# A change to a kernel

A Trainium2 kernel in raw Bass. Each change is traced through the code before it is run; then its result is given, and at the end why.

## The inputs

From the reference program:

~~~python
kernel_name = 'mk_adj_resnorm_d2_adj_r2_7dd7e8'
~~~

The reference program's inputs, by name, type and shape:

~~~text
x: float32 [64, 128, 128]
adj: float32 [64, 128, 128]
nodemask: float32 [64, 128]
L0_gnn_W1: float32 [5, 128, 256]
L0_gnn_b1: float32 [5, 256]
L0_gnn_W2: float32 [5, 256, 128]
L0_gnn_b2: float32 [5, 128]
L0_gnn_fusion_w: float32 [5]
L1_gnn_weight: float32 [5, 128, 128]
L1_gnn_w_ih: float32 [384, 128]
L1_gnn_w_hh: float32 [384, 128]
L1_gnn_b_ih: float32 [384]
L1_gnn_b_hh: float32 [384]
~~~

## The kernel

This version passes the check below. Parts that the changes do not touch are left out, as marked.

~~~python
import concourse.bass as bass
from concourse import mybir
from contextlib import ExitStack
B, N, D = 64, 128, 128
GROUPS = [list(range(25)), [0, 1, 2, 3, 4, 5, 6, 7, 8], [0, 9, 10, 11, 12, 13, 14],
          [6, 7, 8, 12, 13, 14], [3, 4, 5, 9, 10, 11]]
NG = len(GROUPS)
FN = 25
NP = 32
PACK = 128 // NP
HID = 256
HC = HID // 128
LAYERS = 5
GATES = 3 * D
EPS = 1e-5
CB = 16
CHUNKS = B // CB
SB = 4
SLOTS = CB // SB
# ... lines 20 to 22 left out
TILES = [(0, 4, b) for b in range(0, CB, 4)] + [(1, 8, 0), (1, 8, 8)] + [(g, 16, 0) for g in (2, 3, 4)]
NT = len(TILES)
ROWS = [len(GROUPS[g]) * k for g, k, _ in TILES]
TA = [t for t in range(NT) if TILES[t][0] == 0]
TB = [t for t in range(NT) if TILES[t][0] != 0]
OFF = {}
for half in (TA, TB):
    at = 0
    for t in half:
        OFF[t] = at
        at += ROWS[t]
COLS_A, COLS_B = sum(ROWS[t] for t in TA), sum(ROWS[t] for t in TB)
# ... lines 35 to 57 left out
class Plan:
    ADJ, Y, HA, HB, SA, SB, OA, OB, GATHER, BACK, REST = 2, 3, 4, 5, 6, 7, 7, 8, 9, 10, (12, 13)
# ... lines 60 to 65 left out
HALVES = (range(SB // 2), range(SB // 2, SB))
EVERY = range(SB)
# ... lines 68 to 74 stand in the diff
    c = next_chunk(w)
    return None if c is None or w.i not in Plan.STATS1 else c * SLOTS + Plan.STATS1[w.i]
def apply1(w):
    c = w.sg if w.i < 2 else w.sg + 1
    return [] if c == 0 or c >= CHUNKS else [(c * SLOTS + j, HALVES[h]) for j, h in Plan.APPLY1.get(w.i, [])]
def stats2(w):
    return None if w.sg == 0 or w.i not in Plan.STATS2 else (w.sg - 1) * SLOTS + Plan.STATS2[w.i]
def apply2(w):
    return [] if w.sg == 0 else [((w.sg - 1) * SLOTS + j, HALVES[h]) for j, h in Plan.APPLY2.get(w.i, [])]
ALL_WINDOWS = [Window(k) for k in range(WINDOWS)]
def build(nc, x, adj, nodemask, W1, b1, W2, b2, fusion_w, weight, w_ih, w_hh, b_ih, b_hh, out):
    f32, f32r = mybir.dt.float32, mybir.dt.float32r
    ALU, ACT, AX = mybir.AluOpType, mybir.ActivationFunctionType, mybir.AxisListType
    ctx = ExitStack()
    with ctx:
        ctx.enter_context(nc.allow_non_contiguous_dma(reason="small rows of the adjacency"))
        def sb(name, shape, dt=f32):
            return ctx.enter_context(nc.sbuf_tensor(name, shape, dt))
        def sem(name):
            return ctx.enter_context(nc.semaphore(name))
# ... lines 95 to 107 left out
        wh = sb("wh", [128, 2, GATES], f32r)
# ... lines 109 to 117 left out
        fw = sb("fw", [128, NG])
        fmx = sb("fmx", [128, 1])
# ... lines 120 to 122 left out
        fb2 = sb("fb2", [128, NG])
        ac = sb("ac", [128, CHUNKS, NT, FN])
        member = sb("member", [128, NT, FN])
        unit = sb("unit", [128, NT, FN])
        ksel = {k: sb(f"ksel{k}", [128, k]) for k in (4, 8, 16)}
        am = sb("am", [128, NT, FN])
        deg = sb("deg", [128, NT])
        safe = sb("safe", [128, NT])
        zero = sb("zero", [128, NT])
        dinv = sb("dinv", [128, CHUNKS, NT])
        minus_half = sb("minus_half", [128, NT])
        xt = sb("xt", [128, NT, D])
        s2 = sb("s2", [128, NT, D])
        bda = sb("bda", [128, COLS_A])
        bdb = sb("bdb", [128, COLS_B])
        na = sb("na", [128, COLS_A])
        nb = sb("nb", [128, COLS_B])
# ... lines 140 to 143 left out
        fused = sb("fused", [128, CB * NP])
        part = sb("part", [128, COLS_B])
# ... lines 146 to 154 left out
        P = [ctx.enter_context(nc.psum_tensor(f"p{i}", [128, 512], f32)) for i in range(8)]
        PR, PH, PZ, PI, PT, PG, PL, PM = P
        WF_BANKS = (3, 4, 6, 7, 3)
        ALONE = dict(adj=(P[0], P[2]), y=(P[5], P[4]), ha=(P[0], P[2]), hb=(P[5], P[3]), s=(P[4], P[1], P[0]),
                     o=(P[2], P[5]))
        BACK0 = (P[4], P[1], P[7], P[2])
# ... lines 161 to 166 stand in the diff
        bin_, bhn = biasc[:, BI + 2:BI + 3], biasc[:, BI + 5:BI + 6]
        wir_in, whr_in, fw_in, w_in, mask_in, wl_in, w1_in, w2_in, xt_in, xta_in, xt_pool_in, xa_in = map(sem, (
            "wir_in", "whr_in", "fw_in", "w_in", "mask_in", "wl_in", "w1_in", "w2_in", "xt_in", "xta_in", "xt_pool_in", "xa_in"))
        x0_in, a0_in = [sem(f"x0_in{h}") for h in range(2)], [sem(f"a0_in{h}") for h in range(2)]
        ac_in = [sem(f"ac{c}_in") for c in range(CHUNKS)]
        ac_act_in = sem("ac_act_in")
        ac_pool_in = [sem(f"ac{c}_pool_in") for c in range(2)]
        wit_ok, wlt_ok, table_ok, sub_ok, f0_ps, x0_ok, a0_ok = map(sem, (
            "wit_ok", "wlt_ok", "table_ok", "sub_ok", "f0_ps", "x0_ok", "a0_ok"))
# ... lines 176 to 182 stand in the diff
        r_ps, i_ps, z_ps, T_ps, X_ps, F_ps, G_ps = map(sem, ("r_ps", "i_ps", "z_ps", "T_ps", "X_ps", "F_ps", "G_ps"))
        r_ok, z_ok, n_ok, t1_ok, c_ok, d_ok, e_ok, h_ok = map(sem, ("r_ok", "z_ok", "n_ok", "t1_ok", "c_ok", "d_ok", "e_ok", "h_ok"))
        hi_ok, lo_ok, nat_ok, ghi_ok, glo_ok = map(sem, ("hi_ok", "lo_ok", "nat_ok", "ghi_ok", "glo_ok"))
        bn1, ln1_st, ln1_rs, ln1_ok, sum_ok, bn2, ln2_st, ln2_rs, ln2_ok, out_ok = map(sem, (
            "bn1", "ln1_st", "ln1_rs", "ln1_ok", "sum_ok", "bn2", "ln2_st", "ln2_rs", "ln2_ok", "out_ok"))
        gathered, dev1, dev2, ln1_dve, ln1_pool, hT_ok = map(sem, (
            "gathered", "dev1", "dev2", "ln1_dve", "ln1_pool", "hT_ok"))
        block = ctx.enter_context(nc.Block())
        def tile_rows(dram, c, t):
            g, k, b0 = TILES[t]
            for i, v, n in runs(GROUPS[g]):
                yield i * k, n * k, dram[c * CB + b0:c * CB + b0 + k, v:v + n, :].rearrange("k n d -> n k d")
        def load_adj_rows(eng, c, tiles, done):
            for t in tiles:
                for r0, n, src in tile_rows(adj, c, t):
                    eng.dma_start(ac[r0:r0 + n, c, t, :], src[:, :, 0:FN]).then_inc(done, 16)
        def load_x_rows(eng, c, tiles, done):
            for t in tiles:
# ... lines 201 to 203 left out
            eng.dma_start(dst[:, b:b + CB // 2, :], src[b:b + CB // 2, :, :].rearrange("b n d -> n b d")).then_inc(done, 16)
        def load_chunk(eng, c):
# ... lines 206 to 211 stand in the diff
        def n_runs(tiles):
            return sum(len(runs(GROUPS[TILES[t][0]])) for t in tiles)
        SP_ADJ, ACT_ADJ, POOL_ADJ = TB[0:2] + TB[3:4] + TA[0:1], TB[2:3] + TA[1:2], TB[4:5] + TA[2:4]
        SP_ADJ1, POOL_ADJ1 = TA, TB
        XT_SP, XT_POOL = TB[0:3], TB[3:5]
        def gather_parts():
            rows_ = fused[:].rearrange("p (b n) -> p b n", n=NP)
            def cols(g):
                a, b = group_cols(g)
                return part[:, a:b]
# ... lines 222 to 225 left out
            for g in (3, 4):
                v = GROUPS[g][0]
# ... lines 228 to 233 stand in the diff
            load_adj_rows(sp, 0, SP_ADJ, ac_in[0])
            load_x_rows(sp, 0, TA, xta_in)
            load_x_rows(sp, 0, XT_SP, xt_in)
            sp.dma_start(w2[:], W2.rearrange("g (c h) d -> h g c d", c=HC)).then_inc(w2_in, 16)
            sp.wait_ge(ac_zero, 2)
            load_adj_rows(sp, 1, SP_ADJ1, ac_in[1])
            for h in range(2):
                load_half(sp, xn, x, h * CB // 2, x0_in[h])
                load_half(sp, an, adj, h * CB // 2, a0_in[h])
# ... lines 243 to 263 left out
        def counter(eng, signal):
            n = [0]
            def link(ins):
                n[0] += 1
                ins.then_inc(signal, 1)
                eng.wait_ge(signal, n[0])
            return link
        @block.gpsimd
        def _(pool):
            link = counter(pool, pool_c)
            nc.gpsimd.memset(ac[:, 0], 0.0).then_inc(ac_zero, 1)
            link(nc.gpsimd.memset(ident[:], 0.0))
# ... lines 276 to 279 left out
            link(nc.gpsimd.memset(minus_half[:], -0.5))
            pool.dma_start(fw[:], fusion_w.partition_broadcast(128)).then_inc(fw_in, 16)
# ... lines 282 to 300 stand in the diff
                        src = a_t[:, :, v:v + n] if s == 1 else a_t[:, 0, v:v + 12].rearrange("p (s m) -> p s m", s=2)[:, :, 0:n]
                        a = nt * s
                        d = bdb[0:r, o + i * k:o + i * k + a * n * k].rearrange("p (a m k) -> p a m k", a=a, k=k)
                        last = nc.gpsimd.tensor_tensor(
                            d, src.unsqueeze(3).to_broadcast([r, a, n, k]),
                            ksel[k][0:r, :].unsqueeze(1).unsqueeze(1).to_broadcast([r, a, n, k]), ALU.mult)
                    last.then_inc(bdb_ok, 1)
# ... lines 308 to 314 left out
            def gather(c):
                pool.wait_ge(oa_ok, c + 1)
                for g, done, (into, these) in gather_parts():
                    pool.wait_ge(ob_ok, (NG - 1) * c + g)
                    if done:
                        pool.wait_ge(gathered, ADDS * c + done)
                    nc.gpsimd.tensor_tensor(into, into, these, ALU.add).then_inc(gathered, 1)
# ... lines 322 to 328 left out
            def deviation(ag, rs, nm, done, visit):
                nc.gpsimd.tensor_scalar(rs, ag[:, :, 1], EPS, 1.0, ALU.add, ALU.mult).then_inc(done, 1)
                nc.gpsimd.tensor_scalar(nm, ag[:, :, 0], -1.0, 0.0, ALU.mult, ALU.add).then_inc(done, 1)
# ... lines 332 to 334 left out
                return nc.gpsimd.tensor_tensor(nm, nm, rs, ALU.mult)
# ... lines 336 to 338 left out
                deviation(ag1[:, o], rs1[:, o], nm1[:, o], dev1, visit).then_inc(ln1_rs, 1)
            def deviation2(visit):
# ... lines 341 to 354 stand in the diff
            norm1(1)
# ... lines 356 to 362 stand in the diff
                    gather(c)
                pool.wait_ge(n_ok, w.k + 1)
                nc.gpsimd.tensor_tensor(dg[:, w.k % 2, :], hT[:, w.slot, :], ng[:, w.k % 2, :], ALU.subtract).then_inc(d_ok, 1)
# ... lines 366 to 372 stand in the diff
                    deviation2(stats2(w))
                if c is not None and w.i in Plan.ONES:
                    ones(c * SLOTS + Plan.ONES[w.i])
                if w.sg + 2 < CHUNKS and w.i == Plan.POWER:
                    power(w.sg + 2)
                if w.sg + 2 < CHUNKS and w.i == Plan.SPREAD:
                    spread(w.sg + 2)
# ... lines 380 to 382 left out
        def _(act):
            act.dma_start(wir, w_ih.rearrange("(c e) d -> e c d", c=3)).then_inc(wir_in, 16)
            act.wait_ge(ac_zero, 1)
# ... lines 386 to 388 left out
            def load_rows(r0, src):
                act.dma_start(rows[r0:r0 + src.shape[0], :], src).then_inc(w_in, 16)
            def high_weights(l):
                act.wait_ge(prep_f, l + 1)
# ... lines 393 to 403 stand in the diff
            def hidden_a(c):
                for h in range(HC):
                    act.wait_ge(h_ps, 4 * c + 1 + h)
                    nc.scalar.activation(ha[:, h, :], banks(c)["ha"][h][:, 0:COLS_A], ACT.Relu, bias=b1c(0, h)).then_inc(ha_ok, 1)
            def hidden_b1(c):
                act.wait_ge(h_ps, 4 * c + 4)
                for g in range(1, NG):
                    a, b = group_cols(g)
                    last = nc.scalar.activation(hb[:, 1, a:b], banks(c)["hb"][1][:, a:b], ACT.Relu, bias=b1c(g, 1))
                last.then_inc(hb1_ok, 1)
            def second_a(c):
                act.wait_ge(s_ps, 3 * c + 1)
                nc.scalar.copy(s2[0:ROWS[0], 0:4, :],
                               banks(c)["s"][0][0:ROWS[0], :].rearrange("p (t d) -> p t d", t=4)).then_inc(sa_ok, 1)
            def output_a(c):
                act.wait_ge(o_ps, 2 * c + 1)
                nc.scalar.activation(fused[:].rearrange("p (t k n) -> p t k n", k=PACK, n=NP)[:, :, :, 0:FN],
# ... lines 421 to 428 stand in the diff
            def norm1(visit, some=EVERY):
                o = visit % SLOTS
                if 0 in some:
                    act.wait_ge(ln1_rs, visit + 1)
                for q in some:
                    xq = xn[:, visit * SB + q, :]
                    last = nc.scalar.activation(xq, xq, ACT.Identity, bias=nm1[:, o, q:q + 1], scale=rs1[:, o, q:q + 1])
                if SB - 1 in some or visit < SLOTS:
                    last.then_inc(ln1_ok, 1)
            def norm2(visit, some=EVERY):
                o = visit % SLOTS
                if 0 in some:
# ... lines 441 to 449 left out
            nc.scalar.copy(wit, P[0][:, 0:GATES]).then_inc(wit_ok, 1)
            act.wait_ge(prep_t, 2)
            nc.scalar.copy(wlt[:, 0:4, :], P[2][:].rearrange("p (l d) -> p l d", l=4))
            nc.scalar.copy(wlt[:, 4, :], P[3][:, GATES:512]).then_inc(wlt_ok, 1)
# ... lines 454 to 465 left out
            nc.scalar.copy(biasc[:], P[3][:, 128:128 + NG * HC + NG + 6]).then_inc(prep_a, 1)
            act.wait_ge(prep_t, 3)
            nc.scalar.copy(wh[:, 0, :], P[1][:, 0:GATES]).then_inc(prep_hi, 1)
# ... lines 469 to 472 left out
            act.wait_ge(b_ok, 1)
            output_a(0)
# ... lines 475 to 480 stand in the diff
            def state(visit, bank):
                if visit < SLOTS:
# ... lines 483 to 485 left out
                nc.scalar.copy(hT[:, visit % SLOTS, :], bank[:]).then_inc(hT_ok, 1)
            def aggregated(m, bank):
                act.wait_ge(G_ps, m + 1)
                nc.scalar.copy(ghi[:, m % SLOTS, :], bank[:]).then_inc(ghi_ok, 1)
# ... lines 490 to 495 left out
            for w in ALL_WINDOWS:
# ... lines 497 to 513 left out
                if w.out == "step":
                    act.wait_ge(T_ps, w.turned + 1)
                    nc.scalar.copy(nat[:, w.old], PT[:].rearrange("p (b d) -> p b d", b=SB)).then_inc(nat_ok, 1)
# ... lines 517 to 519 left out
                nc.scalar.activation(rg[:, p, :], PR[:], ACT.Sigmoid, bias=gb[:, 0:1]).then_inc(r_ok, 1)
                for visit, some in apply1(w):
                    norm1(visit, some)
                for visit, some in apply2(w):
                    norm2(visit, some)
                if w.enter is not None and k >= 2:
                    state(w.enter, PL)
                    high_state(w.enter, PL)
                if k == 0:
                    state(1, PM)
                    norm1(2, HALVES[0])
                if k in (1, 2):
# ... lines 532 to 545 stand in the diff
                    act.wait_ge(h_ok, k)
                    nc.scalar.copy(hhi[:, w.prev, :], hT[:, w.prev, :]).then_inc(hi_ok, 1)
# ... lines 548 to 550 left out
        def _(dve):
            link = counter(dve, dve_c)
            TT, TS, STT = nc.vector.tensor_tensor, nc.vector.tensor_scalar, nc.vector.scalar_tensor_tensor
            nc.vector.memset(spare[:], 0.0).then_inc(table_ok, 1)
            link(nc.vector.memset(member[:], 0.0))
            link(nc.vector.memset(unit[:], 0.0))
            dve.wait_ge(ident_ok, 1)
            for t, (g, k, _) in enumerate(TILES):
                for i, v, n in runs(GROUPS[g]):
                    nc.vector.memset(member[:, t, v:v + n], 1.0)
                    nc.vector.reduce_sum(unit[:, t, v:v + n],
                                         ident[:, i * k:(i + n) * k].rearrange("p (n k) -> p n k", k=k), AX.X)
            for k in ksel:
                last = nc.vector.reduce_sum(ksel[k][:], ident[:].rearrange("p (n k) -> p k n", k=k), AX.X)
# ... lines 565 to 572 stand in the diff
                    dve.wait_ge(ac_pool_in[c], 16 * n_runs(POOL_ADJ))
                elif c == 1:
                    dve.wait_ge(ac_in[c], 16 * n_runs(SP_ADJ1))
                    dve.wait_ge(ac_pool_in[c], 16 * n_runs(POOL_ADJ1))
                else:
                    dve.wait_ge(ac_in[c], 16 * n_runs(range(NT)))
# ... lines 579 to 615 stand in the diff
                nc.vector.tensor_copy(yb[:], banks(c)["y"][1][:, 0:COLS_B]).then_inc(yb_ok, 1)
            def hidden_b0(c):
                dve.wait_ge(h_ps, 4 * c + 3)
                for g in range(1, NG):
                    a, b = group_cols(g)
                    last = TS(hb[:, 0, a:b], banks(c)["hb"][0][:, a:b], b1c(g, 0), 0.0, ALU.add, ALU.max)
                last.then_inc(hb0_ok, 1)
            def second_b1(c):
                dve.wait_ge(s_ps, 3 * c + 2)
                nc.vector.tensor_copy(s2[0:ROWS[4], 4:6, :], banks(c)["s"][1][0:ROWS[4], 0:256].rearrange("p (t d) -> p t d", t=2)).then_inc(sb_ok, 1)
            def second_b2(c):
                dve.wait_ge(s_ps, 3 * c + 3)
                bank = banks(c)["s"][2]
                nc.vector.tensor_copy(s2[0:ROWS[6], 6, :], bank[0:ROWS[6], 0:128])
                nc.vector.tensor_copy(s2[0:ROWS[7], 7:9, :], bank[0:ROWS[7], 128:384].rearrange("p (t d) -> p t d", t=2)).then_inc(sb_ok, 1)
            def gather(c):
                dve.wait_ge(oa_ok, c + 1)
                for g, done, (into, these) in gather_parts():
                    dve.wait_ge(ob_ok, (NG - 1) * c + g)
                    if done:
                        dve.wait_ge(gathered, ADDS * c + done)
                    TT(into, into, these, ALU.add).then_inc(gathered, 1)
            def add_visit(visit):
# ... lines 639 to 641 left out
                TT(xv, xv, BACK0[visit][0:FN, :], ALU.add).then_inc(x0_ok, 1)
            def ones(visit):
                dve.wait_ge(a0_in[visit // 2], 16)
                ab = an[:, visit * SB:(visit + 1) * SB, :]
                TS(ab, ab, 0.0, 0.0, ALU.is_equal, ALU.is_equal).then_inc(a0_ok, 1)
            def add(c, first, some=range(PACK)):
# ... lines 648 to 651 left out
                for q in some:
                    rows_q = banks(c)["f"][q * NP:q * NP + FN, :].rearrange("p (t d) -> p t d", d=D)
                    TT(xc[:, lo:hi, q, :], xc[:, lo:hi, q, :], rows_q[:, lo:hi, :], ALU.add).then_inc(x_ok, 1)
# ... lines 655 to 667 left out
            def low_weights(l):
                dve.wait_ge(prep_hi, l + 1 if l < 4 else l + 2)
                TT(wf[:, l, 1, :], P[WF_BANKS[l]][:, 0:GATES], wf[:, l, 0, :], ALU.subtract).then_inc(prep_lo, 1)
# ... lines 671 to 681 left out
            def lo_neighbours(m, bank):
                dve.wait_ge(ghi_ok, m + 1)
                TT(glo[:, m % SLOTS, :], bank[:], ghi[:, m % SLOTS, :], ALU.subtract).then_inc(glo_ok, 1)
            def end_step(k, s):
                p = (k - 1) % 2
                dve.wait_ge(d_ok, k)
                TT(dg[:, p, :], zg[:, p, :], dg[:, p, :], ALU.mult).then_inc(e_ok, 1)
                dve.wait_ge(e_ok, k)
                TT(hT[:, s, :], ng[:, p, :], dg[:, p, :], ALU.add).then_inc(h_ok, 1)
            def leave(visit, bank):
                dve.wait_ge(F_ps, visit + 1)
                for q in EVERY:
                    b = visit * SB + q
                    last = STT(xn[:, b, :], bank[:, q * D:(q + 1) * D], maskc[:, b:b + 1], xn[:, b, :], ALU.mult, ALU.add)
                last.then_inc(sum_ok, 1)
            def norm2(visit):
# ... lines 698 to 702 left out
                dve.wait_ge(bn2, visit + 1)
                for q in EVERY:
# ... lines 705 to 729 stand in the diff
            link(TS(fw[:], fw[:], fsum[:], None, ALU.mult))
            dve.wait_ge(prep_a, 1)
# ... lines 732 to 737 stand in the diff
            norm1(0)
            add_visit(1)
# ... lines 740 to 743 left out
            lo_state(0, PL)
            dve.wait_ge(prep_a, 2)
            low_weights(4)
            lo_neighbours(0, PG)
# ... lines 748 to 754 stand in the diff
                if c is not None:
                    if w.i == adjacency_in(c):
                        adjacency(c)
                    if w.i == Plan.Y:
                        neighbours(c)
                    if w.i == Plan.HB:
                        hidden_b0(c)
                    if w.i == Plan.SA:
                        second_b1(c)
                    if w.i == Plan.SB:
# ... lines 765 to 775 left out
                if w.sg + 2 < CHUNKS and w.i == Plan.DEGREES:
                    degrees(w.sg + 2)
                if k and ALL_WINDOWS[k - 1].turn == "step":
                    lo_state(k + 2)
                if k in (1, 2):
                    lo_state(k + 1, PL)
                dve.wait_ge(r_ok, k + 1)
                STT(cg[:, p, :], PH[:], bhn, rg[:, p, :], ALU.add, ALU.mult).then_inc(t1_ok, 1)
                dve.wait_ge(i_ps, k + 1)
                dve.wait_ge(t1_ok, k + 1)
                TT(cg[:, p, :], cg[:, p, :], PI[:], ALU.add).then_inc(c_ok, 1)
# ... lines 787 to 797 stand in the diff
                    lo_neighbours(k + 2, PG)
                if w.sg + 2 < CHUNKS and w.i == Plan.SCALED:
                    scaled(w.sg + 2)
            final = B // SB - 1
            norm2(final - 3)
            leave(final - 1, PT)
# ... lines 804 to 806 left out
            leave(final, PL)
            norm2(final)
        @block.tensor
        def _(pe):
            MM, TR = nc.tensor.matmul, nc.tensor.transpose
            pe.wait_ge(ident_ok, 1)
# ... lines 813 to 849 stand in the diff
                    pe.wait_ge(xt_in, 16 * (n_runs(XT_SP) + n_runs(range(NT)) * c))
                for half, nn, bank, ready in ((TA, na, banks(c)["y"][0], na_ok), (TB, nb, banks(c)["y"][1], nb_ok)):
                    if c == 0 and half is TB:
                        pe.wait_ge(xt_in, 16 * n_runs(XT_SP))
                        pe.wait_ge(xt_pool_in, 16 * n_runs(XT_POOL))
                        pe.wait_ge(prep_lo, 2)
                    if c:
                        pe.wait_ge(ready, len(half) * (c + 1))
                    for i, t in enumerate(half):
# ... lines 859 to 863 left out
            def hidden_a(c):
# ... lines 865 to 867 left out
                for h in range(HC):
                    MM(banks(c)["ha"][h][:, 0:COLS_A], w1[:, 0, h * 128:(h + 1) * 128], ya[:], start=True, stop=True).then_inc(h_ps, 1)
# ... lines 870 to 890 left out
            def second_b1(c):
                pe.wait_ge(hb0_ok, c + 1)
                pe.wait_ge(hb1_ok, c + 1)
                times_w2(TB[0:2], hb, banks(c)["s"][1])
            def second_b2(c):
                if c:
                    pe.wait_ge(sa_ok, c + 1)
                times_w2(TB[2:5], hb, banks(c)["s"][2])
            def output_a(c):
                pe.wait_ge(sa_ok, c + 1)
                if c:
                    pe.wait_ge(sb_ok, 2 * c + 1)
                for t in TA:
                    r, o = ROWS[t], OFF[t]
# ... lines 905 to 914 stand in the diff
                for t in range(CB // PACK):
                    last = TR(banks(c)["f"][:, t * D:(t + 1) * D], fused[:, t * 128:(t + 1) * 128], ident[:])
                last.then_inc(f_ps, 1)
            def stay_warm(n, bank):
                for _ in range(n):
                    TR(bank[:, 0:128], ident[:], ident[:])
            def back_visit(visit):
                for q in range(SB):
                    b = visit * SB + q
                    last = TR(BACK0[visit][0:FN, q * D:(q + 1) * D], fused[:, b * NP:b * NP + FN], ident[:])
                last.then_inc(f0_ps, 1)
            stay_warm(20, PM)
            pe.wait_ge(wir_in, 16)
# ... lines 928 to 933 stand in the diff
            TR(P[3][:, GATES:512], wl[:, 4, :], ident[:]).then_inc(prep_t, 1)
            pe.wait_ge(whr_in, 16)
# ... lines 936 to 946 stand in the diff
            pe.wait_ge(w_in, 16 * 4)
            TR(P[3][:, 128:128 + nr], rows[:], ident[0:nr, 0:nr]).then_inc(prep_t, 1)
# ... lines 949 to 954 left out
            pe.wait_ge(prep_lo, 3)
            second_b1(0)
            second_b2(0)
            output_a(0)
            output_b(0)
# ... lines 960 to 971 stand in the diff
                return last
            def aggregate(m, bank, src):
                b = visit_of(m) * SB
                for q in range(SB):
                    last = MM(bank[:, q * N:(q + 1) * N], src(q), an[:, b + q, :], start=True, stop=True)
                last.then_inc(G_ps, 1)
            def product(bank, w, g, xhi, xlo, start, stop):
                cols = slice(g * D, (g + 1) * D)
                MM(bank[:], w[:, 0, cols], xhi, start=start, stop=False)
                MM(bank[:], w[:, 0, cols], xlo, start=False, stop=False)
                return MM(bank[:], w[:, 1, cols], xhi, start=False, stop=stop)
            def entering(visit):
                return lambda q: xn[:, visit * SB + q, :]
            def enter(visit, bank):
# ... lines 986 to 988 left out
                if visit == 0:
                    pe.wait_ge(ln1_dve, 1)
# ... lines 991 to 996 stand in the diff
                xhi, xlo = hhi[:, s, :], hlo[:, s, :]
# ... lines 998 to 1003 stand in the diff
                        MM(bank[:], wh[:, 1, g * D:(g + 1) * D], xhi, start=False, stop=False)
                    pe.wait_ge(lo_ok, 1)
                    for bank, g in gates:
                        MM(bank[:], wh[:, 0, g * D:(g + 1) * D], xlo, start=False, stop=bank is PH)
                else:
                    pe.wait_ge(lo_ok, made(k))
                    pe.wait_ge(r_ok, k)
                    product(PR, wh, 0, xhi, xlo, True, False)
                    pe.wait_ge(t1_ok, k)
                    product(PH, wh, 2, xhi, xlo, True, True)
                    pe.wait_ge(z_ok, k)
# ... lines 1015 to 1021 stand in the diff
                        adjacency(c)
                    if w.i == Plan.Y:
                        neighbours(c)
                    if w.i == Plan.HA:
                        hidden_a(c)
                    if w.i == Plan.HB:
                        hidden_b(c)
                    if w.i == Plan.SA:
# ... lines 1030 to 1035 left out
                    if w.i == Plan.OB:
                        output_b(c)
                    if w.i == Plan.BACK:
                        back(c)
                if k == 0:
                    enter(1, PM)
                if k in (1, 2):
                    pe.wait_ge(hT_ok, 2 * k - 1)
# ... lines 1044 to 1049 stand in the diff
                if w.enter is not None and k >= 2:
                    pe.wait_ge(ob_ok, (NG - 1) * (w.enter // SLOTS + 1))
                    pe.wait_ge(hi_ok, k + 2)
                    pe.wait_ge(hT_ok, w.enter)
                    enter(w.enter, PL)
                pe.wait_ge(ghi_ok, k + 1)
                pe.wait_ge(glo_ok, k + 1)
                xhi, xlo = ghi[:, s, :], glo[:, s, :]
                wl_now = wf[:, w.l]
                product(PR, wl_now, 0, xhi, xlo, False, True).then_inc(r_ps, 1)
# ... lines 1060 to 1062 left out
                product(PZ, wl_now, 1, xhi, xlo, False, True).then_inc(z_ps, 1)
                if k == 0:
                    pe.wait_ge(a0_ok, 2)
# ... lines 1066 to 1085 stand in the diff
                    pe.wait_ge(sum_ok, visit_of(k - 1) + 1)
                turn(bank, lambda q: hT[:, k % SLOTS, q * 128:(q + 1) * 128]).then_inc(F_ps, 1)
_INS = ["x", "adj", "nodemask", "L0_gnn_W1", "L0_gnn_b1", "L0_gnn_W2", "L0_gnn_b2", "L0_gnn_fusion_w",
# ... lines 1089 to 1104 left out
~~~

## The check

Each version is built for the chip and then run in the instruction-level simulator with its race detector on. The run must end, and the outputs must be finite and agree with the reference within bounds. A version can fail by a data race, a semaphore race, a deadlock, NaN or inf, wrong values, a read of memory that it has not written, or a refusal by the build. The simulator fills memory that was never written with NaN and refuses most reads of bytes that still belong to an earlier tile. The race detector takes semaphore waits and drains, with what follows from them, as order. Queue order serves between TensorE's matmuls and transposes, except in the row-tile case below; on another engine it does not order a compute instruction's write after an earlier compute instruction's read, whatever the distance. It also counts as data races, when nothing orders them, two engines on one PSUM bank and 32-partition quadrant, reads included; two matmuls from different row tiles of one tiling mode into one bank and quadrant; and two Pool instructions in which different Q7 cores both read or both write the same 16 partitions, the cores being counted from each operand's start partition. A wait on an engine's compute instruction covers its earlier compute instructions. Most reads of SBUF or PSUM bytes last written under another tensor's name are refused, padding included.

## Change 1, to the kernel above

~~~diff
--- before.py
+++ after.py
@@ -68,7 +68,7 @@
 def made(k):
     return SLOTS + 1 if k == SLOTS - 1 else SLOTS if k == SLOTS else k + 1
 def adjacency_in(c):
-    return Plan.Y if c == 1 else Plan.ADJ
+    return None if c == 1 else Plan.ADJ
 def next_chunk(w):
     return w.sg + 1 if w.sg + 1 < CHUNKS else None
 def stats1(w):
@@ -161,6 +161,8 @@
         SHARED = dict(adj=(PL, PM), y=(PL, PM), ha=(PL, PM), hb=(PL, PM), s=(PL, PM, PL), o=(PM, PL), f=PM)
         def banks(c):
             return SHARED if c else ALONE
+        def adj_banks(c):
+            return (P[0], P[5]) if c == 1 else banks(c)["adj"]
         def b1c(g, c):
             return biasc[:, g * HC + c:g * HC + c + 1]
         BI = NG * HC + NG
@@ -176,7 +178,8 @@
         ident_ok, ac_zero, dve_c, pool_c, exp_ok = map(sem, ("ident_ok", "ac_zero", "dve_c", "pool_c", "exp_ok"))
         prep_t, prep_a, prep_f, prep_hi, prep_lo, fw_ok, b_ok = map(sem, (
             "prep_t", "prep_a", "prep_f", "prep_hi", "prep_lo", "fw_ok", "b_ok"))
-        prep_c, deg_ok, pow_ok, am_ok, bda_ok, bdb_ok = map(sem, ("prep_c", "deg_ok", "pow_ok", "am_ok", "bda_ok", "bdb_ok"))
+        prep_c, deg_ok, pow_ok, am_ok, bda_ok, bdb_ok, bdb_dve, og_ps = map(sem, (
+            "prep_c", "deg_ok", "pow_ok", "am_ok", "bda_ok", "bdb_ok", "bdb_dve", "og_ps"))
         t_ps, y_ps, h_ps, s_ps, o_ps, f_ps = map(sem, ("t_ps", "y_ps", "h_ps", "s_ps", "o_ps", "f_ps"))
         na_ok, nb_ok, ya_ok, yb_ok, ha_ok, hb0_ok, hb1_ok, sa_ok, sb_ok, oa_ok, ob_ok, x_ok, a_ok = map(sem, (
             "na_ok", "nb_ok", "ya_ok", "yb_ok", "ha_ok", "hb0_ok", "hb1_ok", "sa_ok", "sb_ok", "oa_ok", "ob_ok", "x_ok", "a_ok"))
@@ -206,6 +209,8 @@
             for dst, src in ((xn, x), (an, adj)):
                 for b in (c * CB, c * CB + CB // 2):
                     load_half(eng, dst, src, b, xa_in)
+        def spread_a(c):
+            return len(TA) * min(c + 1, 2) + max(c - 1, 0)
         def group_cols(g):
             mine = [t for t in TB if TILES[t][0] == g]
             return OFF[mine[0]], OFF[mine[-1]] + ROWS[mine[-1]]
@@ -228,6 +233,7 @@
                 yield g, 2, (rows_[:, :, v:v + 12].rearrange("p k (s n) -> p s n k", s=2)[:, :, 0:3, :],
                              cols(g).rearrange("p (s n k) -> p s n k", s=2, n=3))
         ADDS = 5
+        PIECES = {4: [(0, 0, 1, 9)], 6: [(0, 0, 1, 1), (1, 9, 1, 6)], 7: [(0, 6, 2, 3)], 8: [(0, 3, 2, 3)]}
         @block.sync
         def _(sp):
             sp.wait_ge(ac_zero, 1)
@@ -282,19 +288,20 @@
             load_x_rows(pool, 0, XT_POOL, xt_pool_in)
             def power(c):
                 pool.wait_ge(deg_ok, c + 1)
-                for some in (slice(0, len(TA)), slice(len(TA), NT)) if c == 0 else (slice(0, NT),):
+                for some in (slice(len(TA), NT), slice(0, len(TA))) if c == 0 else (slice(0, NT),):
                     nc.gpsimd.tensor_tensor(dinv[:, c, some], safe[:, some], minus_half[:, some], ALU.pow).then_inc(pow_ok, 1)
             def spread(c):
                 pool.wait_ge(am_ok, c + 1)
                 if c:
                     pool.wait_ge(t_ps, 2 * c)
+                if c > 1:
                     a_t = am[0:ROWS[0], 0:4, :]
                     d = bda[0:ROWS[0], :].rearrange("p (a m k) -> p a m k", a=4, k=4)
                     nc.gpsimd.tensor_tensor(d, a_t.unsqueeze(3).to_broadcast([ROWS[0], 4, FN, 4]),
                                             ksel[4][0:ROWS[0], :].unsqueeze(1).unsqueeze(1).to_broadcast([ROWS[0], 4, FN, 4]),
                                             ALU.mult).then_inc(bda_ok, 1)
-                for t0, nt, pieces in ((4, 2, [(0, 0, 1, 9)]), (6, 1, [(0, 0, 1, 1), (1, 9, 1, 6)]),
-                                       (7, 1, [(0, 6, 2, 3)]), (8, 1, [(0, 3, 2, 3)])):
+                for t0 in (4, 6, 7, 8) if c else (4, 6):
+                    nt, pieces = 2 if t0 == 4 else 1, PIECES[t0]
                     k, r, o = TILES[t0][1], ROWS[t0], OFF[t0]
                     a_t = am[0:r, t0:t0 + nt, :]
                     for i, v, s, n in pieces:
@@ -341,14 +348,16 @@
                 pool.wait_ge(ln2_st, visit + 1)
                 o = visit % SLOTS
                 deviation(ag2[:, o], rs2[:, o], nm2[:, o], dev2, visit).then_inc(ln2_rs, 1)
+            nc.gpsimd.memset(ac[:, 1:], 0.0).then_inc(ac_zero, 1)
+            link(nc.gpsimd.memset(fused[:], 0.0))
             power(0)
             spread(0)
-            nc.gpsimd.memset(ac[:, 1:], 0.0).then_inc(ac_zero, 1)
-            link(nc.gpsimd.memset(fused[:], 0.0))
             load_adj_rows(pool, 1, POOL_ADJ1, ac_pool_in[1])
             pool.dma_start(maskr[:], nodemask).then_inc(mask_in, 16)
             pool.wait_ge(sub_ok, 1)
             nc.gpsimd.tensor_tensor(fw[:], euler[:], fw[:], ALU.pow).then_inc(exp_ok, 1)
+            power(1)
+            spread(1)
             ones(2)
             deviation1(0)
             deviation1(1)
@@ -356,7 +365,6 @@
             ones(3)
             deviation1(2)
             norm1(2)
-            power(1)
             for w in ALL_WINDOWS:
                 c = next_chunk(w)
                 if c is not None and w.i == Plan.GATHER:
@@ -366,7 +374,6 @@
                 if w.k == 0:
                     deviation1(3)
                     norm1(3)
-                    spread(1)
                 if stats1(w) is not None:
                     deviation1(stats1(w))
                 if stats2(w) is not None:
@@ -393,11 +400,17 @@
                 nc.scalar.copy(wf[:, l, 0, :], P[WF_BANKS[l]][:, 0:GATES]).then_inc(prep_hi, 1)
             def adjacency(c):
                 act.wait_ge(t_ps, 2 * c + 1)
-                bank = banks(c)["adj"][0]
+                bank = adj_banks(c)[0]
                 for t in TA:
                     r, o = ROWS[t], OFF[t]
                     nc.scalar.activation(na[0:r, o:o + r], bank[0:r, o:o + r], ACT.Identity,
                                          scale=dinv[0:r, c, t:t + 1]).then_inc(na_ok, 1)
+            def adjacency_b1():
+                act.wait_ge(t_ps, 4)
+                for t in TB:
+                    r, o = ROWS[t], OFF[t]
+                    nc.scalar.activation(nb[0:r, o:o + r], adj_banks(1)[1][0:r, o:o + r], ACT.Identity,
+                                         scale=dinv[0:r, 1, t:t + 1]).then_inc(nb_ok, 1)
             def neighbours(c):
                 act.wait_ge(y_ps, 2 * c + 1)
                 nc.scalar.copy(ya[:], banks(c)["y"][0][:, 0:COLS_A]).then_inc(ya_ok, 1)
@@ -421,8 +434,11 @@
                                      banks(c)["o"][0][:, 0:COLS_A].rearrange("p (t n k) -> p t k n", t=4, n=FN),
                                      ACT.Relu, bias=fb2[:, 0:1], scale=fw[:, 0:1]).then_inc(oa_ok, 1)
             def output_b(c):
-                act.wait_ge(o_ps, 2 * c + 2)
                 for g in range(1, NG):
+                    if c == 0 and g < NG - 1:
+                        act.wait_ge(og_ps, g)
+                    else:
+                        act.wait_ge(o_ps, 2 * c + 2)
                     a, b = group_cols(g)
                     nc.scalar.activation(part[:, a:b], banks(c)["o"][1][:, a:b], ACT.Relu, bias=fb2[:, g:g + 1],
                                          scale=fw[:, g:g + 1]).then_inc(ob_ok, 1)
@@ -475,6 +491,8 @@
             output_b(0)
             high_weights(4)
             nc.scalar.copy(maskc[:], P[3][:, GATES:GATES + B]).then_inc(prep_a, 1)
+            adjacency(1)
+            adjacency_b1()
             def high_state(visit, bank):
                 act.wait_ge(X_ps, visit + 1)
                 nc.scalar.copy(hhi[:, visit % SLOTS, :], bank[:]).then_inc(hi_ok, 1)
@@ -532,14 +550,15 @@
                     state(k + 1, PL)
                 act.wait_ge(z_ps, k + 1)
                 nc.scalar.activation(zg[:, p, :], PZ[:], ACT.Sigmoid, bias=gb[:, 1:2]).then_inc(z_ok, 1)
+                if k == 0:
+                    aggregated(1, PT)
                 act.wait_ge(c_ok, k + 1)
                 nc.scalar.activation(ng[:, p, :], cg[:, p, :], ACT.Tanh, bias=bin_).then_inc(n_ok, 1)
-                if k == 0:
-                    aggregated(1, PT)
                 if k == 1:
                     norm1(3, HALVES[0])
-                if k in (1, 2):
-                    aggregated(k + 1, PG)
+                    aggregated(2, PG)
+                if k == 2:
+                    aggregated(3, PT)
                 if w.feed and k >= 2:
                     aggregated(k + 2, PG)
                 if w.turn == "step":
@@ -565,8 +584,8 @@
             link(last)
             def degrees(c):
                 if c:
-                    dve.wait_ge(bda_ok, len(TA) + c - 1)
-                    dve.wait_ge(bdb_ok, 4 * c)
+                    dve.wait_ge(bda_ok, spread_a(c - 1))
+                    dve.wait_ge(bdb_ok, 4 * c - 2)
                 if c == 0:
                     dve.wait_ge(ac_in[c], 16 * n_runs(SP_ADJ))
                     dve.wait_ge(ac_act_in, 16 * n_runs(ACT_ADJ))
@@ -579,37 +598,52 @@
                 flat = am[:].rearrange("p t m -> p (t m)")
                 TT(flat, ac[:, c].rearrange("p t m -> p (t m)"), member[:].rearrange("p t m -> p (t m)"),
                    ALU.mult).then_inc(prep_c, 1)
-                dve.wait_ge(prep_c, 5 * c - (c > 0) + 1)
+                dve.wait_ge(prep_c, 5 * c - min(c, 2) + 1)
                 TT(flat, flat, unit[:].rearrange("p t m -> p (t m)"), ALU.add).then_inc(prep_c, 1)
-                dve.wait_ge(prep_c, 5 * c - (c > 0) + 2)
+                dve.wait_ge(prep_c, 5 * c - min(c, 2) + 2)
                 nc.vector.reduce_sum(deg[:], am[:], AX.X).then_inc(prep_c, 1)
-                dve.wait_ge(prep_c, 5 * c - (c > 0) + 3)
+                dve.wait_ge(prep_c, 5 * c - min(c, 2) + 3)
                 STT(safe[:], deg[:], 0.0, deg[:], ALU.is_equal, ALU.add).then_inc(deg_ok, 1)
                 TS(zero[:], deg[:], 0.0, None, ALU.not_equal).then_inc(prep_c, 1)
             def scaled(c):
                 dve.wait_ge(pow_ok, c + 2)
-                dve.wait_ge(prep_c, 5 * c - (c > 0) + 4)
+                dve.wait_ge(prep_c, 5 * c - min(c, 2) + 4)
                 TT(dinv[:, c, :], dinv[:, c, :], zero[:], ALU.mult).then_inc(prep_c, 1)
-                dve.wait_ge(prep_c, 5 * c - (c > 0) + 5)
+                dve.wait_ge(prep_c, 5 * c - min(c, 2) + 5)
                 TT(am[:], am[:], dinv[:, c, :].unsqueeze(2).to_broadcast(am[:].shape), ALU.mult).then_inc(am_ok, 1)
             def scaled_part(tiles):
                 part_ = slice(tiles[0], tiles[-1] + 1)
-                dve.wait_ge(pow_ok, 1 if tiles is TA else 2)
+                dve.wait_ge(pow_ok, 1 if tiles is TB else 2)
                 dve.wait_ge(prep_c, 4)
                 link(TT(dinv[:, 0, part_], dinv[:, 0, part_], zero[:, part_], ALU.mult))
                 if tiles is TB:
-                    TT(am[:, part_, :], am[:, part_, :], dinv[:, 0, part_].unsqueeze(2).to_broadcast(am[:, part_, :].shape),
-                       ALU.mult).then_inc(am_ok, 1)
-            def spread(t):
+                    scaled_rows(0, part_)
+            def scaled_rows(c, some):
+                TT(am[:, some, :], am[:, some, :], dinv[:, c, some].unsqueeze(2).to_broadcast(am[:, some, :].shape),
+                   ALU.mult).then_inc(am_ok, 1)
+            def scaled1():
+                dve.wait_ge(pow_ok, 3)
+                dve.wait_ge(prep_c, 8)
+                link(TT(dinv[:, 1, :], dinv[:, 1, :], zero[:], ALU.mult))
+                scaled_rows(1, slice(len(TA), NT))
+            def spread(c, t):
                 k, r, o = TILES[t][1], ROWS[t], OFF[t]
-                STT(bda[0:r, o:o + r].rearrange("p (m k) -> p m k", k=k),
-                    am[0:r, t, :].unsqueeze(2).to_broadcast([r, FN, k]), dinv[0:r, 0, t:t + 1],
-                    ksel[k][0:r, :].unsqueeze(1).to_broadcast([r, FN, k]), ALU.mult, ALU.mult).then_inc(bda_ok, 1)
+                if t in TA:
+                    if c:
+                        dve.wait_ge(t_ps, 2 * c - 1)
+                    STT(bda[0:r, o:o + r].rearrange("p (m k) -> p m k", k=k),
+                        am[0:r, t, :].unsqueeze(2).to_broadcast([r, FN, k]), dinv[0:r, c, t:t + 1],
+                        ksel[k][0:r, :].unsqueeze(1).to_broadcast([r, FN, k]), ALU.mult, ALU.mult).then_inc(bda_ok, 1)
+                else:
+                    (_, v, a, n), = PIECES[t]
+                    TT(bdb[0:r, o:o + r].rearrange("p (a m k) -> p a m k", a=a, k=k),
+                       am[0:r, t, v:v + 12].rearrange("p (s m) -> p s m", s=2)[:, :, 0:n].unsqueeze(3).to_broadcast([r, a, n, k]),
+                       ksel[k][0:r, :].unsqueeze(1).unsqueeze(1).to_broadcast([r, a, n, k]), ALU.mult).then_inc(bdb_dve, 1)
             def adjacency(c):
                 dve.wait_ge(t_ps, 2 * c + 2)
                 for t in TB:
                     r, o = ROWS[t], OFF[t]
-                    TS(nb[0:r, o:o + r], banks(c)["adj"][1][0:r, o:o + r], dinv[0:r, c, t:t + 1], None,
+                    TS(nb[0:r, o:o + r], adj_banks(c)[1][0:r, o:o + r], dinv[0:r, c, t:t + 1], None,
                        ALU.mult).then_inc(nb_ok, 1)
             def neighbours(c):
                 dve.wait_ge(y_ps, 2 * c + 2)
@@ -705,25 +739,23 @@
                     last = nc.vector.bn_aggr(ag2[:, o, q, :], st2[:, o, q, :])
                 last.then_inc(ln2_st, 1)
             degrees(0)
+            dve.wait_ge(fw_in, 16)
+            link(nc.vector.tensor_reduce(fmx[:], fw[:], AX.X, ALU.max, negate=True))
+            TS(fw[:], fw[:], fmx[:], None, ALU.add).then_inc(sub_ok, 1)
+            scaled_part(TB)
+            dve.wait_ge(am_ok, 1)
+            spread(0, 7)
+            spread(0, 8)
+            scaled_part(TA)
+            for t in TA:
+                spread(0, t)
             low_weights(0)
-            scaled_part(TA)
-            spread(0)
-            spread(1)
-            scaled_part(TB)
-            spread(2)
-            spread(3)
             low_weights(1)
             adjacency(0)
             neighbours(0)
             dve.wait_ge(prep_hi, 5)
             TT(wh[:, 1, :], P[1][:, 0:GATES], wh[:, 0, :], ALU.subtract).then_inc(prep_lo, 1)
-            dve.wait_ge(fw_in, 16)
-            link(nc.vector.tensor_reduce(fmx[:], fw[:], AX.X, ALU.max, negate=True))
-            TS(fw[:], fw[:], fmx[:], None, ALU.add).then_inc(sub_ok, 1)
             hidden_b0(0)
-            low_weights(2)
-            second_b1(0)
-            second_b2(0)
             dve.wait_ge(exp_ok, 1)
             link(nc.vector.reduce_sum(fsum[:], fw[:], AX.X))
             link(nc.vector.reciprocal(fsum[:], fsum[:]))
@@ -732,6 +764,13 @@
             TT(gb[:], biasc[:, BI:BI + 2], biasc[:, BI + 3:BI + 5], ALU.add)
             TT(fb2[:], biasc[:, NG * HC:BI], fw[:], ALU.mult).then_inc(b_ok, 1)
             low_weights(3)
+            degrees(1)
+            second_b1(0)
+            low_weights(2)
+            second_b2(0)
+            scaled1()
+            for t in TA:
+                spread(1, t)
             gather(0)
             ones(0)
             add_visit(0)
@@ -748,7 +787,6 @@
             norm1(2)
             ones(1)
             lo_state(1, PM)
-            degrees(1)
             for w in ALL_WINDOWS:
                 k, s, p = w.k, w.slot, w.k % 2
                 c = next_chunk(w)
@@ -787,11 +825,10 @@
                 if w.turn:
                     end_step(k, w.prev)
                 if k == 0:
+                    lo_neighbours(1, PT)
                     norm1(3)
-                    scaled(1)
-                    lo_neighbours(1, PT)
                 if k in (1, 2):
-                    lo_neighbours(k + 1, PG)
+                    lo_neighbours(k + 1, PG if k == 1 else PT)
                 if k >= 2 and w.enter is not None:
                     lo_state(k + 2)
                 if k >= 2 and w.feed:
@@ -813,37 +850,36 @@
             def fused_weights(l):
                 MM(P[WF_BANKS[l]][:, 0:GATES], wlt[:, l, :], wit, start=True, stop=True).then_inc(prep_f, 1)
             def turn_adjacency(c, t):
-                half, bd, bank = (0, bda, banks(c)["adj"][0]) if t in TA else (1, bdb, banks(c)["adj"][1])
+                half, bd, bank = (0, bda, adj_banks(c)[0]) if t in TA else (1, bdb, adj_banks(c)[1])
                 r, o = ROWS[t], OFF[t]
                 return TR(bank[0:r, o:o + r], bd[0:r, o:o + r], ident[0:r, 0:r])
             def adjacency(c):
-                pe.wait_ge(bda_ok, len(TA) + c)
+                pe.wait_ge(bda_ok, spread_a(c))
                 for t in TA:
                     last = turn_adjacency(c, t)
                 last.then_inc(t_ps, 1)
-                pe.wait_ge(bdb_ok, 4 * c + 4)
+                pe.wait_ge(bdb_ok, 4 * c + 2)
                 for t in TB:
                     last = turn_adjacency(c, t)
                 last.then_inc(t_ps, 1)
             def first_adjacency():
+                pe.wait_ge(bdb_dve, 1)
+                turn_adjacency(0, 7)
+                pe.wait_ge(bdb_dve, 2)
+                turn_adjacency(0, 8)
                 pe.wait_ge(bda_ok, 1)
                 turn_adjacency(0, 0)
-                stay_warm(8, P[5])
                 pe.wait_ge(bdb_ok, 1)
                 turn_adjacency(0, 4)
                 turn_adjacency(0, 5)
                 pe.wait_ge(bda_ok, 2)
                 turn_adjacency(0, 1)
-                pe.wait_ge(bdb_ok, 2)
-                turn_adjacency(0, 6)
                 pe.wait_ge(bda_ok, 3)
                 turn_adjacency(0, 2)
-                pe.wait_ge(bdb_ok, 3)
-                turn_adjacency(0, 7)
                 pe.wait_ge(bda_ok, 4)
                 turn_adjacency(0, 3).then_inc(t_ps, 1)
-                pe.wait_ge(bdb_ok, 4)
-                turn_adjacency(0, 8).then_inc(t_ps, 1)
+                pe.wait_ge(bdb_ok, 2)
+                turn_adjacency(0, 6).then_inc(t_ps, 1)
             def neighbours(c):
                 pe.wait_ge(xta_in, 16 * n_runs(TA))
                 if c:
@@ -905,10 +941,14 @@
                     last = MM(banks(c)["o"][0][:, o:o + r], s2[0:r, t, :], na[0:r, o:o + r], start=True, stop=True)
                 last.then_inc(o_ps, 1)
             def output_b(c):
-                pe.wait_ge(sb_ok, 2 * c + 2)
+                pe.wait_ge(sb_ok, 2 * c + 2 if c else 1)
                 for t in TB:
+                    if c == 0 and t == TB[2]:
+                        pe.wait_ge(sb_ok, 2)
                     r, o = ROWS[t], OFF[t]
                     last = MM(banks(c)["o"][1][:, o:o + r], s2[0:r, t, :], nb[0:r, o:o + r], start=True, stop=True)
+                    if c == 0 and t in TB[1:4]:
+                        last.then_inc(og_ps, 1)
                 last.then_inc(o_ps, 1)
             def back(c):
                 pe.wait_ge(gathered, ADDS * (c + 1))
@@ -928,6 +968,7 @@
             for i in range(3):
                 last = TR(P[0][:, i * 128:(i + 1) * 128], wir[:, i, :], ident[:])
             last.then_inc(prep_t, 1)
+            stay_warm(13, PM)
             pe.wait_ge(wl_in, 16)
             for l in range(4):
                 TR(P[2][:, l * 128:(l + 1) * 128], wl[:, l, :], ident[:])
@@ -936,11 +977,12 @@
             for i in range(3):
                 last = TR(P[1][:, i * 128:(i + 1) * 128], whr[:, i, :], ident[:])
             last.then_inc(prep_t, 1)
+            stay_warm(5, PM)
             pe.wait_ge(wit_ok, 1)
             pe.wait_ge(wlt_ok, 1)
             for l in range(4):
                 fused_weights(l)
-            stay_warm(6, P[5])
+            stay_warm(2, P[5])
             first_adjacency()
             neighbours(0)
             nr = NG * HC + NG + 6
@@ -960,12 +1002,13 @@
             pe.wait_ge(mask_in, 16)
             TR(P[3][:, GATES:GATES + B], maskr[:], ident[0:B, 0:B])
             fused_weights(4)
-            stay_warm(8, P[4])
+            stay_warm(4, P[4])
             pe.wait_ge(gathered, ADDS)
-            for visit in range(SLOTS):
+            back_visit(0)
+            adjacency(1)
+            for visit in range(1, SLOTS):
                 back_visit(visit)
-            for _ in range(40):
-                MM(PR[:, 0:128], wh[:, 0, 0:128], wh[:, 0, 128:256], start=True, stop=True)
+            stay_warm(18, PL)
             def turn(bank, src):
                 for q in range(SB):
                     last = TR(bank[:, q * 128:(q + 1) * 128], src(q), ident[:])
@@ -991,6 +1034,7 @@
                 turn(bank, entering(visit)).then_inc(X_ps, 1)
             enter(0, PL)
             pe.wait_ge(a0_ok, 1)
+            pe.wait_ge(nb_ok, 2 * len(TB))
             aggregate(0, PG, entering(0))
             for w in ALL_WINDOWS:
                 k, s = w.k, w.slot
@@ -998,6 +1042,7 @@
                 pe.wait_ge(hi_ok, made(k))
                 if k == 0:
                     pe.wait_ge(x0_ok, SLOTS)
+                    pe.wait_ge(na_ok, 2 * len(TA))
                     gates = ((PR, 0), (PH, 2), (PZ, 1))
                     for bank, g in gates:
                         MM(bank[:], wh[:, 0, g * D:(g + 1) * D], xhi, start=True, stop=False)
@@ -1015,7 +1060,7 @@
                     product(PZ, wh, 1, xhi, xlo, True, False)
                 c = next_chunk(w)
                 if c is not None:
-                    if w.i == Plan.ADJ and c > 1:
+                    if w.i == adjacency_in(c):
                         pe.wait_ge(hi_ok, k + 2)
                         pe.wait_ge(hT_ok, SLOTS * c)
                         pe.wait_ge(x_ok, 2 * PACK * (c - 1))
@@ -1044,6 +1089,8 @@
                     enter(k + 1, PL)
                 if w.out:
                     pe.wait_ge(h_ok, k - 1)
+                    if k == 3:
+                        pe.wait_ge(glo_ok, 4)
                     if k >= 3 and layer_of(k - 3) == LAYERS - 1:
                         pe.wait_ge(sum_ok, visit_of(k - 3) + 1)
                     turn(PT, lambda q: hT[:, w.old, q * 128:(q + 1) * 128]).then_inc(T_ps if w.out == "step" else F_ps, 1)
@@ -1066,20 +1113,20 @@
                     pe.wait_ge(prep_lo, 6)
                     aggregate(1, PT, entering(1))
                 if k in (1, 2):
-                    pe.wait_ge(glo_ok, 2 * k - 1)
                     pe.wait_ge(a_ok, k)
-                    aggregate(k + 1, PG, entering(k + 1))
+                    if k == 1:
+                        pe.wait_ge(glo_ok, 1)
+                    else:
+                        pe.wait_ge(nat_ok, 1)
+                    aggregate(k + 1, PG if k == 1 else PT, entering(k + 1))
                 if w.feed and k >= 2:
-                    pe.wait_ge(glo_ok, k + 2)
+                    pe.wait_ge(glo_ok, k + 2 if k > 2 else 3)
                     if w.enter is not None:
                         pe.wait_ge(a_ok, w.enter - 1)
                         aggregate(k + 2, PG, entering(w.enter))
                     else:
                         pe.wait_ge(nat_ok, w.turned + 1)
                         aggregate(k + 2, PG, lambda q: nat[:, w.old, q, :])
-                if k == adjacency_in(1) - 1:
-                    pe.wait_ge(hT_ok, SLOTS)
-                    adjacency(1)
             for k, bank in ((WINDOWS - 2, PT), (WINDOWS - 1, PL)):
                 pe.wait_ge(h_ok, k + 1)
                 if bank is PT:
~~~

### Trace

1. Hunks in order.
- `adjacency_in(1)` becomes `None`; `adj_banks(1)` is (P[0], P[5]).
- New semaphores `bdb_dve` and `og_ps`; new helper `spread_a`; new table `PIECES`.
- Pool: `power(0)` does the TB half first; `spread` leaves `bda` to DVE for c<2 and tiles 7, 8 to DVE for c=0; the memsets of `ac[:, 1:]` and `fused` move up; `power(1)`/`spread(1)` move before the windows.
- ACT: `adjacency` uses `adj_banks`; `adjacency_b1` is new; `output_b(0)` waits on `og_ps` per group; `aggregated(1..3)` change place or bank.
- DVE: `prep_c` counts, `scaled1`, `spread(c, t)`, a reordered preamble, `degrees(1)` moved up.
- PE: `first_adjacency` reordered, `output_b(0)` split, `stay_warm` counts and banks, `adjacency(1)` after `back_visit(0)`, aggregate 3 in PT.

2. Do the `prep_c` counts still fit? `degrees(0)` gives 4. `degrees(1)` has base 5-1=4, waits for 5, 6, 7 and leaves 8. `scaled1` waits for 8 and adds none, since it uses `link`. `degrees(2)` has base 10-2=8, leaves 12, and `scaled(2)` waits for 12, then 13. `degrees(3)` has base 13. They fit.

3. `bda_ok`: DVE gives 4 for c=0 and 4 for c=1, Pool 1 each after that. `spread_a` is 4, 8, 9, 10, which matches. `bdb_ok`: Pool gives 2 for c=0 (t0 = 4 and 6) and 4 for each later chunk, so PE waits 4c+2 = 2, 6, 10, 14. `degrees(c)` waits 4c-2, the total after chunk c-1. `pow_ok`: 2 from c=0, then 3; `scaled1` waits for 3 and `scaled(2)` for 4. `am_ok` gives 1, 2, 3, 4. All are met.

4. Is `am` overwritten in `degrees(1)` while DVE's own `spread(0, 7)` may still read it? `dve.wait_ge(bda_ok, spread_a(c - 1))` waits for 4, made by `spread(0, 3)`, later on the same queue, and a wait covers earlier instructions of that engine. Pool's reads close with `bdb_ok` 2. `safe` is rewritten after `pow_ok` 2, awaited in `scaled_part(TA)`.

5. Are the new DVE operands legal? For t=7, `PIECES[7]` is (0, 6, 2, 3), r = 96, and `bdb[0:96, o:o+96]` splits into a=2, m=3, k=16. `am[0:96, 7, 6:18]` splits into two runs of six, and the first three of each are vertices 6-8 and 12-14, group 3. For t=8, v=3 gives 3-5 and 9-11. All inputs start at partition 0. Only SBUF is read.

6. `spread(1, t)` on DVE writes `bda` after `t_ps` 1, which `turn_adjacency(0, 3)` raises after tiles 0, 1, 2. Pool's `spread(1)` writes `bdb` after `t_ps` 2, raised by tile 6, the last transpose. Both writes are ordered.

7. Do the new banks of `adjacency(1)` collide with old readers? P[0] was `banks(0)["s"][2]`, read by DVE `second_b2(0)`; PE waits `sb_ok` 2 in `output_b(0)`. P[5] was `banks(0)["o"][1]`, read by ACT; PE waits `gathered` 5, and DVE's gather has waited for `ob_ok` 4. Free at that point. ACT's writes to `na`/`nb` follow `t_ps` 3 and 4, raised behind `output_a(0)` and `output_b(0)` on PE. Before the windows reuse them, `pe.wait_ge(nb_ok, 2 * len(TB))` precedes aggregate 0 in PG, and `na_ok` 8 precedes the products into PR.

8. `stay_warm(18, PL)` writes P[6], where `low_weights(2)` reads layer 2. DVE's order is now `low_weights(3)`, `low_weights(2)`, then `gather(0)`; PE has waited for `gathered` 5, so that read is over. `pe.wait_ge(prep_lo, 3)` still means `low_weights(0)`, `low_weights(1)` and `wh`. Other `prep_lo` waits may lie in left-out lines, which are not guessed at.

9. Can the new preamble deadlock? Pool passes `sub_ok` early, gives `exp_ok`, then waits for `deg_ok` 2 in `power(1)`. DVE reaches `degrees(1)` after `exp_ok`, which is already given. `scaled1` waits for `power(1)`; `spread(1)` on Pool waits for `am_ok` 2 and `t_ps` 2. DVE then gathers, PE passes `gathered` 5 and runs `adjacency(1)`, which ACT awaits only after `output_b(0)`. No cycle is found.

10. PE `output_b(0)`: TB is tiles 4 to 8, all into `banks(0)["o"][1]` = P[5], on 128 partitions. Tile 5 raises `og_ps` to 1, tile 6 to 2, tile 7 to 3, tile 8 raises `o_ps`. On ACT, g=1 waits `act.wait_ge(og_ps, g)` = 1 and reads `banks(c)["o"][1][:, a:b]`, the columns of tiles 4 and 5. The values are ready and the columns are disjoint from those still to come.

11. But is ACT's read ordered against PE's next matmul into the same bank? After tile 5, PE waits only for `sb_ok` 2, which DVE's `second_b2(0)` raises; that depends on `s_ps` 3 and DVE's own queue, not on `ob_ok`. PE then writes tile 6 into P[5]. For g=2, ACT starts on `og_ps` 2 while PE issues tiles 7 and 8 with no wait at all. For g=3, ACT reads on `og_ps` 3 while PE writes tile 8. No printed line makes PE wait for ACT between these matmuls.

12. Do disjoint columns rescue it? The Trainium skill's PSUM page says that engines must be kept apart by bank and 32-partition quadrant rather than by address, and that a TensorE write beside a ScalarE read of the same bank raises a collision even at different columns. The read `[:, a:b]` and the matmul outputs `[:, o:o + r]` cover all four quadrants. The old code waited for `o_ps` 2 before any group, so every matmul was complete; the new wait removes that. The check counts this as a data race.

13. Remaining places. At k=2, aggregate 3 goes to PT after `nat_ok` 1, so step 0's ACT copy out of PT is done; the turn into PT at k=3 waits for `glo_ok` 4, so aggregate 3 has been read. The PG wait at k=2 is `glo_ok` 3, the reads of aggregate 2. These close.

14. Weighing: the counts, shapes and buffer reuse close. The pairs in step 11 are unordered on every schedule, and the last has only one matmul between release and conflict. The values would be right, so the forecast is a report from the race detector on bank P[5] in `output_b(0)`: PE's matmuls of tiles 6 to 8 against ACT's activations of groups 1 to 3.

Verdict before the run: it fails with a data race (chance of passing: 7 in 100).

### Result

The version failed with a data race.

~~~text
PsumBankConflict: PSUM bank conflict (core 0): Activation READ(p5) and the earlier PE WRITE(p5) both use PSUM bank 5, partitions 0-31, and nothing orders them: the earlier instruction is PE instruction #111 and engine Activation is only synchronized with PE instructions through #108.
Prior Instruction I-3867 :  PE Matmult out=[dt.float32@p5_set+352:[[512, 128], [1, 96]]] in=[dt.float32@nb_set+352:[[448, 96], [1, 96]], dt.float32@s2_set+1024:[[1152, 96], [1, 128]]] start_tensor_calc=True stop_tensor_calc=True tile_size=(128, 128) tile_position=(0, 0)  update:S[o_ps]++1
Current Instruction I-775 : ACT Activation wait:S[og_ps]>=1 out=[dt.float32@part_set:[[448, 128], [1, 144]]] in=[dt.float32@p5_set:[[512, 128], [1, 144]], dt.float32@fb2_set+1:[[5, 128], [1, 1]], dt.float32@fw_set+1:[[5, 128], [1, 1]], 0] func=ActivationFunctionType.Relu  update:S[ob_ok]++1
~~~

## Trying a fix

Steps 11 and 12 found it: `og_ps>=1` releases ACT I-775 (group 1, columns 0-143 of `p5`) after PE #108, tile 5, while PE #111 (I-3867), tile 8 at column 352, still writes bank 5. All group reads must follow `o_ps` 2; the early `sb_ok` start can stay.

~~~diff
--- before.py
+++ after.py
@@ -179,6 +179,6 @@
         prep_t, prep_a, prep_f, prep_hi, prep_lo, fw_ok, b_ok = map(sem, (
             "prep_t", "prep_a", "prep_f", "prep_hi", "prep_lo", "fw_ok", "b_ok"))
-        prep_c, deg_ok, pow_ok, am_ok, bda_ok, bdb_ok, bdb_dve, og_ps = map(sem, (
-            "prep_c", "deg_ok", "pow_ok", "am_ok", "bda_ok", "bdb_ok", "bdb_dve", "og_ps"))
+        prep_c, deg_ok, pow_ok, am_ok, bda_ok, bdb_ok, bdb_dve = map(sem, (
+            "prep_c", "deg_ok", "pow_ok", "am_ok", "bda_ok", "bdb_ok", "bdb_dve"))
         t_ps, y_ps, h_ps, s_ps, o_ps, f_ps = map(sem, ("t_ps", "y_ps", "h_ps", "s_ps", "o_ps", "f_ps"))
         na_ok, nb_ok, ya_ok, yb_ok, ha_ok, hb0_ok, hb1_ok, sa_ok, sb_ok, oa_ok, ob_ok, x_ok, a_ok = map(sem, (
@@ -435,9 +435,6 @@
                                      ACT.Relu, bias=fb2[:, 0:1], scale=fw[:, 0:1]).then_inc(oa_ok, 1)
             def output_b(c):
+                act.wait_ge(o_ps, 2 * c + 2)
                 for g in range(1, NG):
-                    if c == 0 and g < NG - 1:
-                        act.wait_ge(og_ps, g)
-                    else:
-                        act.wait_ge(o_ps, 2 * c + 2)
                     a, b = group_cols(g)
                     nc.scalar.activation(part[:, a:b], banks(c)["o"][1][:, a:b], ACT.Relu, bias=fb2[:, g:g + 1],
@@ -948,6 +945,4 @@
                     r, o = ROWS[t], OFF[t]
                     last = MM(banks(c)["o"][1][:, o:o + r], s2[0:r, t, :], nb[0:r, o:o + r], start=True, stop=True)
-                    if c == 0 and t in TB[1:4]:
-                        last.then_inc(og_ps, 1)
                 last.then_inc(o_ps, 1)
             def back(c):
~~~

`o_ps` 2 comes from tile 8, the last matmul into P[5], so every group read follows all five writes. PE waits on no `ob_ok` inside `output_b(0)`, so no cycle arises, and `ob_ok` keeps its counts. The next writer, `adjacency(1)`, still follows `gathered` 5. The split `sb_ok` waits cover disjoint tiles of `s2`. The main risk is a second fault hidden behind the first, in the reordered preamble, the bank change of aggregate 3 or left-out lines. Chance of passing: 84 in 100.

The patched version passed the check.

The run confirms that the `o_ps` 2 wait removes the reported conflict and that no other fault stood behind it in the simulator; the patched version was not run on a chip. The patch cures the fault and gives up the early group reads and `og_ps`, keeping the split `sb_ok` wait. "All group reads must follow `o_ps` 2" is too strong: PE waiting on `ob_ok` before its next matmul into P[5] would also order them.

## Why change 1 failed

The rule that decides the case is the check's, and that of the Trainium skill's page on PSUM: two engines are kept apart by bank and 32-partition quadrant, not by column. Before the change, `act.wait_ge(o_ps, 2 * c + 2)` stood ahead of every group's read. A chip would be harmed if the accesses overlap: that page measures status 1004 and wrong reads for a TensorE write beside a ScalarE read.

The trace in hindsight. The forecast was right, by the right cause. Steps 11 and 12 decided it. Step 1 is false in "`aggregated(1..3)` change place or bank": `aggregated(2, PG)` still follows `norm1(3, HALVES[0])` at k=1 in PG, so only 1 moves and 3 changes bank. Step 1 also says that `power(1)` moves before the windows: it already stood there, just before `for w in ALL_WINDOWS`, and moved only further up; `spread(1)` is the one that left window 0. Step 14 miscounts the last pair: tile 8 is the next matmul after tile 7's release, so none stands between them. Step 11's later pairs, groups 2 and 3, are real in the printed code but are not named by the message; the patched version has neither, since every group waits for `o_ps` 2. Its pass bears out, for the simulator, the counts, the bank reuse and the absence of a deadlock in steps 2 to 9 and 13.

To carry over. When a reader's wait on a whole series of matmuls is split into waits per group, check whether later matmuls of the series still write the same PSUM bank and quadrants, whatever the columns, with nothing that orders them after the read.
